# A change to a kernel

A Trainium2 kernel in Tile. Each change is traced through the code before it is run; then its result is given, and at the end why.

## The inputs

The reference program's inputs, by name, type and shape:

~~~text
x: float32 [4, 128, 64, 64]
L0_conv_pe: float32 [4096, 128]
L0_conv_norm_g: float32 [128]
L0_conv_norm_b: float32 [128]
L0_conv_conv1_w: float32 [128, 1, 3, 3]
L0_conv_conv1_b: float32 [128]
L0_conv_ca1_w: float32 [32, 128]
L0_conv_ca2_w: float32 [128, 32]
L0_conv_conv2_w: float32 [128, 1, 3, 3]
L0_conv_conv2_b: float32 [128]
L0_conv_head_w: float32 [1, 128]
L0_conv_head_b: float32 [1]
L0_conv_in_proj_w: float32 [512, 128]
L0_conv_conv1d_w: float32 [256, 4]
L0_conv_conv1d_b: float32 [256]
L0_conv_x_proj_w: float32 [40, 256]
L0_conv_dt_proj_w: float32 [256, 8]
L0_conv_dt_proj_b: float32 [256]
L0_conv_A_log: float32 [256, 16]
L0_conv_D: float32 [256]
L0_conv_out_proj_w: float32 [128, 256]
L1_attn_W_in: float32 [128, 512]
L1_attn_W_delta: float32 [256, 256]
L1_attn_W_B: float32 [256, 256]
L1_attn_W_C: float32 [256, 256]
L1_attn_W_out: float32 [256, 128]
L1_attn_A: float32 [256, 256]
L1_attn_D: float32 [256]
L1_ffn_sigma: float32 [16]
L1_ffn_phi: float32 [4096, 16]
L1_ffn_M_u: float32 [4, 3, 128, 128]
L1_ffn_M_phi_plus: float32 [4, 16, 128, 128]
L1_ffn_M_phi_minus: float32 [4, 16, 128, 128]
L1_ffn_log_weights: float32 [4]
L1_ffn_gumbel: float32 [4]
~~~

## The kernel

This version passes the check below. Parts that the changes do not touch are left out, as marked.

~~~python
from contextlib import ExitStack
import concourse.bass as bass
import concourse.tile as tile
from concourse import mybir
from concourse.masks import make_identity
from concourse._compat import with_exitstack
F32 = mybir.dt.float32
AF = mybir.ActivationFunctionType
ALU = mybir.AluOpType
PSUM = bass.MemoryType.PSUM
DRAM = bass.MemoryType.DRAM
AX = mybir.AxisListType.X
NB = 4
L = 4096
PT = 4
@with_exitstack
def layer0_front(ctx: ExitStack, tc, ident, half, w, x, xnt, permd, pqd, mud):
    nc = tc.nc
    cp = ctx.enter_context(tc.tile_pool(name="a_c", bufs=1))
    xp = ctx.enter_context(tc.tile_pool(name="a_x", bufs=1))
    sm = ctx.enter_context(tc.tile_pool(name="a_sm", bufs=2))
    pm = ctx.enter_context(tc.tile_pool(name="a_pm", bufs=6, space=PSUM))
    ps1 = ctx.enter_context(tc.tile_pool(name="a_p1", bufs=2, space=PSUM))
    def load(name, shape, src):
        t = cp.tile(shape, F32, name=name)
        nc.sync.dma_start(t, src)
        return t
    def column(name, src):
        return load(name, [src.shape[0], 1], src.unsqueeze(1))
# ... lines 30 to 37 left out
    d1 = cp.tile([128, PT, 128], F32, name="d1")
    d2 = cp.tile([128, PT, 128], F32, name="d2")
# ... lines 40 to 42 left out
    group = cp.tile([128, 32, 4], F32, name="group")
    nc.vector.memset(group, 0.25)
    nc.gpsimd.affine_select(
        out=group, in_=group, compare_op=ALU.is_ge, fill=0.0, base=0,
        pattern=[[-4, 32], [0, 4]], channel_multiplier=1,
    )
    nc.gpsimd.affine_select(
        out=group, in_=group, compare_op=ALU.is_ge, fill=0.0, base=3,
        pattern=[[4, 32], [0, 4]], channel_multiplier=-1,
    )
    ones = cp.tile([128, 128], F32, name="ones")
    nc.vector.memset(ones, 1.0)
    before = cp.tile([128, 2, 256], F32, name="before")
    nc.vector.memset(before, 1.0)
    nc.gpsimd.affine_select(
        out=before, in_=before, compare_op=ALU.is_gt, fill=0.0, base=0,
        pattern=[[128, 2], [-1, 256]], channel_multiplier=1,
    )
    index = cp.tile([128, 256], F32, name="index")
    nc.gpsimd.iota(
        index, pattern=[[1, 256]], base=0, channel_multiplier=0, allow_small_or_imprecise_dtypes=True
    )
    def bordered(name):
        t = xp.tile([128, 66, 66], F32, tag=name, name=name)
        nc.vector.memset(t[:, 0, :], 0.0)
        nc.vector.memset(t[:, 65, :], 0.0)
        nc.vector.memset(t[:, 1:65, 0:1], 0.0)
        nc.vector.memset(t[:, 1:65, 65:66], 0.0)
        return t, t[:, 1:65, 1:65]
    def conv(img, diag, taps, h, oy):
        ps = pm.tile([128, 8, 64], F32, tag="mm", name="conv")
        sum_ = sm.tile([128, 8, 64], F32, tag="conv", name="sum", bufs=3)
        for tap in range(9):
# ... lines 76 to 78 left out
            if tap < PT:
                nc.tensor.matmul(ps, diag[:, tap, :], rows, start=tap == 0, stop=tap == PT - 1)
            else:
                nc.vector.scalar_tensor_tensor(
                    sum_, rows, taps[:, tap : tap + 1], ps if tap == PT else sum_, ALU.mult, ALU.add
                )
        return sum_
    def by_patch(t, oy):
        return t.rearrange("c (py px oy ox) -> c oy py px ox", px=16, oy=4, ox=4)[:, oy]
# ... lines 88 to 90 left out
    def tokens(b):
        xs = xp.tile([128, 3 + L], F32, tag="xs", name="xs")[:, 0:L]
        nc.sync.dma_start(xs, x[b])
        yield
        st = sm.tile([128, 8, 6], F32, tag="st", name="st")
        for q in range(8):
            nc.vector.bn_stats(st[:, q, :], xs[:, bass.ts(q, 512)])
        mv = sm.tile([128, 2], F32, tag="mv", name="mv")
        nc.vector.bn_aggr(mv, st)
        yield
        gm = sm.tile([128, 1], F32, tag="gm", name="gm")
        sq = sm.tile([128, 1], F32, tag="sq", name="sq")
        same_group = group.rearrange("p a b -> p (a b)")
        gs = ps1.tile([128, 1], F32, tag="one", name="gs")
# ... lines 105 to 108 left out
        gs = ps1.tile([128, 1], F32, tag="one", name="gs")
        nc.tensor.matmul(gs, same_group, sq, start=True, stop=True)
        nc.vector.tensor_scalar(sq, gs, 1e-5, None, ALU.add)
        rs = sm.tile([128, 1], F32, tag="rs", name="rs")
        nc.gpsimd.tensor_tensor(rs, sq, half[:, 0:1], ALU.pow)
        yield
        xg, inside = bordered("xg")
# ... lines 116 to 118 left out
        xp1 = xp.tile([128, L], F32, tag="xp1", name="xp1")
# ... lines 120 to 124 left out
        x1 = xp.tile([128, 2, 16, 128], F32, tag="x1", name="x1", bufs=2)
        stx = sm.tile([128, 2, 16, 6], F32, tag="stx", name="stx")
        st1 = sm.tile([128, 2, 16, 6], F32, tag="st1", name="st1")
        mvx = sm.tile([128, 2, 16, 2], F32, tag="mvx", name="mvx")
        mv1 = sm.tile([128, 2, 16, 2], F32, tag="mv1", name="mv1")
        patches = xp1.rearrange("c (h p o) -> c h o p", h=2, o=16)
        for h in range(2):
            for oy in range(4):
                tp = pm.tile([128, 4, 128], F32, tag="mm", name="tp")
# ... lines 134 to 144 left out
        r1 = sm.tile([128, 2, 16], F32, tag="r1", name="r1")
        ve = sm.tile([128, 2, 16], F32, tag="ve", name="ve")
        nc.vector.tensor_scalar(ve, mv1[:, :, :, 1], 1e-5, None, ALU.add)
        nc.gpsimd.tensor_tensor(
            r1.rearrange("p h o -> p (h o)"), ve.rearrange("p h o -> p (h o)"), half[:, :32], ALU.pow
        )
        m1 = sm.tile([128, 2, 16], F32, tag="m1", name="m1")
        nc.vector.scalar_tensor_tensor(m1, mv1[:, :, :, 0], -1.0, r1, ALU.mult, ALU.mult)
        return xg, x1, mvx, r1, m1
    def ordered(b, xg, x1, mvx, r1, m1):
        f1, inside1 = bordered("f1")
        sums = sm.tile([128, 8], F32, tag="sums", name="sums")
# ... lines 157 to 170 left out
        mean = sm.tile([128, 1], F32, tag="mean", name="mean")
        nc.vector.tensor_reduce(mean, sums, AX, ALU.add)
        nc.vector.tensor_scalar(mean, mean, 1.0 / L, None, ALU.mult)
        hid = ps1.tile([32, 1], F32, tag="one", name="hid")
        nc.tensor.matmul(hid, ca1, mean, start=True, stop=True)
        hs = sm.tile([32, 1], F32, tag="hs", name="hs")
        nc.vector.tensor_scalar(hs, hid, 0.0, None, ALU.max)
        cap = ps1.tile([128, 1], F32, tag="one", name="cap")
        nc.tensor.matmul(cap, ca2, hs, start=True, stop=True)
        ca = sm.tile([128, 1], F32, tag="ca", name="ca")
        nc.scalar.activation(ca, cap, AF.Sigmoid)
        yield
        d2b = xp.tile([128, PT, 128], F32, tag="d2b", name="d2b")
        nc.vector.tensor_scalar(d2b, d2, ca, None, ALU.mult)
        w2b = sm.tile([128, 9], F32, tag="w2b", name="w2b")
        nc.vector.tensor_scalar(w2b, w2, ca, None, ALU.mult)
        yield
        f2 = xp.tile([128, L], F32, tag="f2", name="f2")
# ... lines 189 to 195 left out
        sc = ps1.tile([128, 2, 16], F32, tag="one", name="sc")
# ... lines 197 to 205 left out
        s1 = sm.tile([128, 2, 16], F32, tag="s1", name="s1")
        nc.scalar.activation(s1, sc, AF.Sigmoid, bias=head_b)
        s2 = sm.tile([128, 2, 16], F32, tag="s2", name="s2")
# ... lines 209 to 211 left out
        score = sm.tile([128, 2], F32, tag="score", name="score")
# ... lines 213 to 215 left out
        row = ps1.tile([128, 2, 128], F32, tag="one", name="row")
        for h in range(2):
            dg = sm.tile([128, 128], F32, tag="dg", name="dg")
            nc.vector.tensor_scalar(dg, ident, score[:, h : h + 1], None, ALU.mult)
            nc.tensor.matmul(row[:, h, :], ones, dg, start=True, stop=True)
        scores = sm.tile([128, 256], F32, tag="scores", name="scores")
        nc.vector.tensor_copy(scores, row.rearrange("p h j -> p (h j)"))
        perm = sm.tile([128, 2, 256], F32, tag="perm", name="perm")
        for h in range(2):
            more = sm.tile([128, 1], F32, tag="more", name="more")
            same = sm.tile([128, 1], F32, tag="same", name="same")
            junk = sm.tile([128, 256], F32, tag="junk", name="junk")
            mine = score[:, h : h + 1]
            nc.vector.tensor_scalar(junk, scores, mine, None, ALU.is_gt, ALU.add, accum_out=more)
            junk = sm.tile([128, 256], F32, tag="junk", name="junk")
# ... lines 231 to 236 left out
        for h in range(2):
            tp = ps1.tile([128, 2, 128], F32, tag="one", name="tp1")
            for k in range(2):
                nc.tensor.transpose(tp[:, k, :], perm[:, k, bass.ts(h, 128)], ident)
            pt = sm.tile([128, 256], F32, tag="pt", name="pt")
# ... lines 242 to 244 left out
        xn = xp.tile([128, 3 + L], F32, tag="xs", name="xn")
        nc.vector.memset(xn[:, 0:3], 0.0)
        ranked = xn[:, 3:].rearrange("c (r o) -> c o r", o=16)
        for o in range(0, 16, 2):
            ps = pm.tile([128, 2, 256], F32, tag="mm", name="ranked")
# ... lines 250 to 257 left out
    class Pieces:
        def __init__(self, pieces):
            self.pieces, self.result = pieces, None
        def go(self, n=1000):
            for _ in range(n):
                try:
                    next(self.pieces)
                except StopIteration as e:
                    self.result = self.result or e.value
                    return
    first = Pieces(tokens(0))
    first.go()
    for b in range(NB):
        rest = Pieces(ordered(b, *first.result))
        first = Pieces(tokens(b + 1)) if b + 1 < NB else Pieces(iter(()))
        first.go(1)
        for _ in range(4):
# ... lines 275 to 288 left out
NS = 16
SUB = 256
PJ = 512
@with_exitstack
def layer0_scan(ctx: ExitStack, tc, ident, w, x, xnt, permd, x2, omd, psum, following):
    nc = tc.nc
    ctx.enter_context(tc.manual_schedule())
    cp = ctx.enter_context(tc.tile_pool(name="b_c", bufs=1))
    big = ctx.enter_context(tc.tile_pool(name="b_big", bufs=2))
    sm = ctx.enter_context(tc.tile_pool(name="b_sm", bufs=1))
    wk = ctx.enter_context(tc.tile_pool(name="b_wk", bufs=3))
    dr = ctx.enter_context(tc.tile_pool(name="b_dr", bufs=2, space=DRAM))
    pa = ctx.enter_context(tc.tile_pool(name="b_pa", bufs=1, space=PSUM))
    ps_ = ctx.enter_context(tc.tile_pool(name="b_ps", bufs=1, space=PSUM))
    def load(name, shape, src):
        t = cp.tile(shape, F32, name=name)
        nc.sync.dma_start(t, src)
        return t
    def halves(name, src):
        return load(name, [128, 2], src.rearrange("(k p) -> p k", p=128))
# ... lines 309 to 318 left out
    diag = cp.tile([128, 2, 128], F32, name="diag")
    for k in range(2):
        nc.vector.tensor_scalar(diag[:, k, :], ident, dd[:, k : k + 1], None, ALU.mult)
    an = load("an", [128, 2, NS], w["A_log"].rearrange("(k p) n -> p k n", p=128))
    nc.scalar.activation(an, an, AF.Exp)
    nc.vector.tensor_scalar(an, an, -1.0, None, ALU.mult)
    ow = load("ow", [128, 2, 128], w["out_proj_w"].rearrange("(k p) c -> p k c", p=128))
    last = cp.tile([128, NS, 2], F32, name="last")
    factors = [pa.tile([128, 2, 2, SUB], F32, name=f"f{i}") for i in range(2)]
    for da in factors:
        nc.vector.memset(da[:, :, :, 0:1], 0.0)
    states = pa.tile([128, 2, 2, SUB], F32, name="states")
    def middle():
        return ps_.tile([128, 512], F32, tag="mm", name="mm")
    psum.append(middle)
    def project(b, unit, into):
        xz, dt, dx, af, bcd = into
        xin = big.tile([128, 3 + PJ], F32, tag="xin", name="xin")
        nc.sync.dma_start(xin, xnt[b][:, bass.ds(PJ * unit, 3 + PJ)])
        yield "free"
        yield "free"
        for k in range(2):
            yield "mm"
            ps = middle()
            for i in range(4):
                nc.tensor.matmul(
                    ps, taps[:, i, bass.ts(k, 128)], xin[:, bass.ds(i, PJ)], start=i == 0, stop=i == 3
                )
            yield "hold"
            yield "post"
            nc.scalar.activation(xz[:, k, :], ps, AF.Identity, bias=cb[:, k : k + 1])
        for k in range(2):
            yield "mm"
            ps = middle()
            nc.tensor.matmul(ps, win[:, bass.ts(2 + k, 128)], xin[:, 3:], start=True, stop=True)
            yield "post"
            nc.scalar.copy(xz[:, 2 + k, :], ps)
        yield "free"
        nc.scalar.activation(xz, xz, AF.Silu)
        yield "mm"
        ps = middle()
        for k in range(2):
            nc.tensor.matmul(ps[:96], xw[:, k, :], xz[:, k, :], start=k == 0, stop=k == 1)
        yield "post"
        bc = big.tile([96, PJ], F32, tag="bc", name="bc")
        nc.scalar.copy(bc, ps[:96])
        nc.sync.dma_start(bcd[0], bc[32 : 32 + NS, :])
        nc.sync.dma_start(bcd[1], bc[64 : 64 + NS, :])
        for k in range(2):
            yield "mm"
            ps = middle()
            nc.tensor.matmul(ps, dw[:, bass.ts(k, 128)], bc[0:8, :], start=True, stop=True)
            yield "post"
            nc.scalar.activation(dt[:, k, :], ps, AF.Identity, bias=db[:, k : k + 1])
        yield "free"
        nc.scalar.activation(dt, dt, AF.Softplus)
        yield "free"
        nc.gpsimd.tensor_tensor(dx, dt, xz[:, 0:2, :], ALU.mult)
        yield "free"
        yield "free"
        for i in range(PJ // SUB):
            for k in range(2):
                nc.scalar.activation(
                    af[:, i, :, k], an[:, k, :], AF.Exp, scale=dt[:, k, SUB * i : SUB * i + 1]
                )
    def output(b, unit, yg):
        yield "mm"
        ps = middle()
        for i in range(PJ // 128):
            for k in range(2):
                nc.tensor.matmul(
                    ps[:, bass.ts(i, 128)], yg[:, k, bass.ts(i, 128)], ow[:, k, :], start=k == 0, stop=k == 1
                )
        yield "post"
        ot = sm.tile([128, PJ // 128, 128], F32, tag="ot", name="ot", bufs=2)
        nc.scalar.copy(ot, ps.rearrange("p (i c) -> p i c", c=128))
        rows = omd[b].rearrange("h r o c -> (h r o) c")[bass.ts(unit, PJ)]
        nc.sync.dma_start(rows.rearrange("(i p) c -> p i c", p=128), ot)
    def put_back(b):
        def image(t, h, oy):
            return t[b].rearrange("c (y oy x) -> c y oy x", oy=4, x=64)[:, bass.ts(h, 8), oy, :]
        def load(i):
            h, oy = divmod(i, 4)
            xs = sm.tile([128, 8, 64], F32, tag="xs", name="xs", bufs=2)
            nc.sync.dma_start(xs, image(x, h, oy))
            om = sm.tile([128, 2, 4, 128], F32, tag="om", name="om", bufs=2)
            for r in range(2):
                nc.sync.dma_start(om[:, r], omd[b, r][:, bass.ts(oy, 4)])
            return xs, om
        for _ in range(3):
            yield "free"
        ahead = load(0)
        for i in range(8):
            h, oy = divmod(i, 4)
            (xs, om), ahead = ahead, load(i + 1) if i < 7 else None
            yield "free"
            yield "mm"
            ps = middle()
            for ox in range(4):
                for r in range(2):
                    nc.tensor.matmul(
                        ps[:, bass.ts(ox, 128)], om[:, r, ox, :], perm_t[:, b, r, bass.ts(h, 128)],
                        start=r == 0, stop=r == 1,
                    )
            yield "post"
            dst = xs.rearrange("c py (px ox) -> c py px ox", ox=4)
            nc.vector.tensor_tensor(
                dst, dst, ps.rearrange("c (ox py px) -> c py px ox", ox=4, px=16), ALU.add
            )
            nc.sync.dma_start(image(x2, h, oy), xs)
    units = [(b, unit) for b in range(NB) for unit in range(L // PJ)]
    pairs = NS // 2
    per = PJ // SUB * pairs
    steps = per * len(units)
    def place(j):
        return j // per, j % per // pairs, j % pairs
    def tiles():
        return (
            big.tile([128, 4, PJ], F32, tag="xz", name="xz", bufs=3),
            big.tile([128, 2, PJ], F32, tag="dt", name="dt", bufs=3),
            big.tile([128, 2, PJ], F32, tag="dx", name="dx", bufs=3),
            big.tile([128, PJ // SUB, NS, 2], F32, tag="af", name="af"),
            dr.tile([2, NS, PJ], F32, tag="bcd", name="bcd"),
        )
    def fetch(j):
        n, i, g = place(j)
        bc = wk.tile([128, 2, 2, SUB], F32, tag="bc", name="bcb", bufs=8)
        src = ready[n][4][:, 2 * g : 2 * g + 2, bass.ts(i, SUB)]
        for q in range(2):
            nc.sync.dma_start(bc[:, q], src[q].partition_broadcast(128))
        return bc
    def carry(j):
        n, i, g = place(j)
        if units[n][1] or i:
            cols = bass.ds(2 * g, NS // 2)
            af = ready[n][3]
            nc.gpsimd.tensor_tensor(af[:, i, cols, :], af[:, i, cols, :], last[:, cols, :], ALU.mult)
    def spread(j, bc):
        n, i, g = place(j)
        v = wk.tile([128, 2, 2, SUB], F32, tag="v", name="v", bufs=6)
        nc.gpsimd.tensor_tensor(
            v, ready[n][2][:, :, bass.ts(i, SUB)].unsqueeze(1).broadcast_to((128, 2, 2, SUB)),
            bc[:, 0].unsqueeze(2).broadcast_to((128, 2, 2, SUB)), ALU.mult,
        )
        if units[n][1] or i:
            nc.gpsimd.tensor_tensor(
                v[:, :, :, 0], v[:, :, :, 0], ready[n][3][:, i, 2 * g : 2 * g + 2, :], ALU.add
            )
        return v
    def lift(j):
        n, i, g = place(j)
        for a in range(2):
            for k in range(2):
                nc.scalar.activation(
                    factors[j % 2][:, a, k, 1:], ready[n][1][:, k, SUB * i + 1 : SUB * i + SUB], AF.Exp,
                    scale=an[:, k, 2 * g + a : 2 * g + a + 1],
                )
    def shared(j):
        n, i, g = place(j)
        return g in ((1, 3, 5), (1, 4))[i]
    def scan(j, v):
        n, i, g = place(j)
        flat = "p n k t -> p (n k t)"
        h = v if shared(j) else states
        nc.vector.tensor_tensor_scan(
            h.rearrange(flat), factors[j % 2].rearrange(flat), v.rearrange(flat), 0.0, ALU.mult, ALU.add
        )
        return h
    def keep(j, h):
        n, i, g = place(j)
        nc.vector.tensor_copy(last[:, 2 * g : 2 * g + 2, :], h[:, :, :, SUB - 1])
    def product(j, h, bc):
        mine = shared(j)
        p = wk.tile([128, 2, 2, SUB], F32, tag="pp" if mine else "p", name="p", bufs=2 if mine else 3)
        engine = nc.gpsimd if mine else nc.vector
        engine.tensor_tensor(p, h, bc[:, 1].unsqueeze(2).broadcast_to((128, 2, 2, SUB)), ALU.mult)
        return p
    y = {}
    def add_up(j, p):
        n, i, g = place(j)
        if g == 0:
            y[n, i] = ps_.tile([128, 2, SUB], F32, tag="y", name="y")
        t = y[n, i]
        for a in range(2):
            nc.tensor.matmul(
                t.rearrange("p k t -> p (k t)"), ident, p[:, a].rearrange("p k t -> p (k t)"),
                start=g == 0 and a == 0, stop=False, skip_group_check=True,
            )
        if g == pairs - 1:
            for k in range(2):
                nc.tensor.matmul(
                    t[:, k, :], diag[:, k, :], ready[n][0][:, k, bass.ts(i, SUB)], start=False, stop=True,
                    skip_group_check=True,
                )
    def gated(j):
        n, i, g = place(j)
        if i == 0:
            ygs[n] = big.tile([128, 2, PJ], F32, tag="yg", name="yg")
        cols = bass.ts(i, SUB)
        nc.vector.tensor_tensor(ygs[n][:, :, cols], y.pop((n, i)), ready[n][0][:, 2:4, cols], ALU.mult)
        if i == PJ // SUB - 1:
            b, unit = units[n]
            behind.append(output(b, unit, ygs.pop(n)))
            if unit == L // PJ - 1 and b < NB - 1:
                behind.append(put_back(b))
    class Work:
        def __init__(self, pieces):
            self.pieces = pieces
            self.next()
        def next(self):
            self.kind = next(self.pieces, None)
    ready, ygs, behind = {0: tiles()}, {}, []
    for _ in project(*units[0], ready[0]):
        pass
    fronts, extra, rear, holder = [], [], None, None
    ahead = [1]
    def beside(j):
        nonlocal rear, holder
        if holder:
            keep = holder.kind == "hold"
            holder.next()
            holder = holder if keep else None
        if ahead[0] < len(units) and j >= per * (ahead[0] - 1) - 9:
            ready[ahead[0]] = tiles()
            fronts.append(Work(project(*units[ahead[0]], ready[ahead[0]])))
            ahead[0] += 1
        if j == steps - 64:
            extra.append(Work(following))
        while fronts and fronts[0].kind is None:
            fronts.pop(0)
        if (rear is None or rear.kind is None) and behind:
            rear = Work(behind.pop(0))
        for work in (*fronts, rear, *extra):
            if work and work.kind == "free":
                work.next()
        for work in (*fronts, rear, *extra):
            if work and work.kind == "mm" and holder is None:
                work.next()
                holder = work
    bcs, vs, prods, states_of = {}, {}, {}, {}
    for j in range(-9, steps):
        if 0 <= j + 5 < steps:
            bcs[j + 5] = fetch(j + 5)
        if 0 <= j + 3 < steps:
            if (j + 3) % (pairs // 2) == 0:
                carry(j + 3)
            vs[j + 3] = spread(j + 3, bcs[j + 3])
        if 0 <= j + 1 < steps:
            lift(j + 1)
        if j < 0:
            beside(j)
            continue
        if j and shared(j - 1):
            prods[j - 1] = product(j - 1, states_of.pop(j - 1), bcs.pop(j - 1))
        h = scan(j, vs.pop(j))
        if j >= 2 and (j - 2) % pairs == pairs - 1:
            gated(j - 2)
        if shared(j):
            states_of[j] = h
        else:
            prods[j] = product(j, h, bcs.pop(j))
        keep(j, h)
        if j >= 3 and shared(j - 3):
            add_up(j - 3, prods.pop(j - 3))
        if j and not shared(j - 1):
            add_up(j - 1, prods.pop(j - 1))
        beside(j)
    add_up(steps - 1, prods.pop(steps - 1))
    gated(steps - 1)
    while holder or extra[0].kind or rear and rear.kind or behind:
        beside(steps)
TS = 512
NCH = L // TS
NT = TS // 128
GD = 8
VD = 4
NQ = 5
NK = 16
def spectral_weights(ctx, tc, sigma, m_u, m_plus, m_minus, log_w, gumbel, pqd, mud):
    nc = tc.nc
    cp = ctx.enter_context(tc.tile_pool(name="w_c", bufs=1))
    mp = ctx.enter_context(tc.tile_pool(name="w_m", bufs=2))
    lw = cp.tile([128, 4], F32, name="lw")
    gb = cp.tile([128, 4], F32, name="gb")
    nc.sync.dma_start(lw, log_w.partition_broadcast(128))
    nc.sync.dma_start(gb, gumbel.partition_broadcast(128))
    sig = cp.tile([128, NK], F32, name="sig")
    nc.sync.dma_start(sig, sigma.partition_broadcast(128))
    nc.vector.tensor_tensor(lw, lw, gb, ALU.add)
    top = cp.tile([128, 1], F32, name="top")
    nc.vector.tensor_reduce(top, lw, AX, ALU.max)
    nc.vector.tensor_scalar(lw, lw, top, None, ALU.subtract)
    soft = cp.tile([128, 4], F32, name="soft")
    tot = cp.tile([128, 1], F32, name="tot")
# ... lines 613 to 617 left out
    hard = cp.tile([128, 4], F32, name="hard")
    nc.vector.tensor_scalar(hard, soft, top, None, ALU.is_equal)
    seen = cp.tile([128, 1], F32, name="seen")
    free = cp.tile([128, 1], F32, name="free")
    nc.vector.tensor_copy(seen, hard[:, 0:1])
    for i in range(1, 4):
        nc.vector.tensor_scalar(free, seen, -1.0, 1.0, ALU.mult, ALU.add)
        nc.vector.tensor_tensor(hard[:, i : i + 1], hard[:, i : i + 1], free, ALU.mult)
        nc.vector.tensor_tensor(seen, seen, hard[:, i : i + 1], ALU.max)
    wt = cp.tile([128, 4], F32, name="wt")
    nc.vector.tensor_tensor(wt, hard, soft, ALU.subtract)
    nc.vector.tensor_tensor(wt, wt, soft, ALU.add)
    quarter = cp.tile([128, NK], F32, name="quarter")
    nc.vector.memset(quarter, 0.25)
    nc.gpsimd.tensor_tensor(sig, sig, quarter, ALU.pow)
    both = cp.tile([128, 4, NK], F32, name="both")
    for i in range(4):
        nc.vector.tensor_scalar(both[:, i, :], sig, wt[:, i : i + 1], None, ALU.mult)
    def branch_sums(dst, src, weight):
        for i in range(4):
            nc.scalar.activation(dst(3 - i), src(i), AF.Copy, scale=weight(i))
        for i in range(1, 4):
            nc.gpsimd.tensor_tensor(dst(3 - i), dst(3 - i), dst(4 - i), ALU.add)
    for k in range(3):
        raw = mp.tile([128, 2, 4, 128], F32, tag="raw", name="mu")[:, 0]
        nc.sync.dma_start(raw, m_u[:, k].rearrange("i d e -> d i e"))
        sums = mp.tile([128, 2, 4, 128], F32, tag="sums", name="mue")[:, 0]
        branch_sums(lambda r: sums[:, r], lambda i: raw[:, i], lambda i: wt[:, i : i + 1])
        nc.sync.dma_start(mud[:, :, k], sums)
    def fetch(k):
        raw = mp.tile([128, 2, 4, 128], F32, tag="raw", name="raw")
        nc.sync.dma_start(raw[:, 0], m_plus[:, k].rearrange("i d e -> d i e"))
        nc.sync.dma_start(raw[:, 1], m_minus[:, k].rearrange("i d e -> d i e"))
        return raw
    ahead = fetch(0)
    yield
    for k in range(NK):
        raw, ahead = ahead, fetch(k + 1) if k + 1 < NK else None
        sums = mp.tile([128, 2, 4, 128], F32, tag="sums", name="sums")
        branch_sums(lambda r: sums[:, :, r], lambda i: raw[:, :, i], lambda i: both[:, i, k : k + 1])
        pq = mp.tile([128, 2, 4, 128], F32, tag="pq", name="pq")
        nc.gpsimd.tensor_tensor(pq[:, 0], sums[:, 0], sums[:, 1], ALU.add)
        nc.gpsimd.tensor_tensor(pq[:, 1], sums[:, 0], sums[:, 1], ALU.subtract)
        for side in range(2):
            nc.sync.dma_start(pqd[k, side], pq[:, side])
        yield
def layer1_weights(nc, pool, w_in, w_delta, w_b, w_c, w_out, a_t):
    win = pool.tile([128, 512], F32, name="win")
    nc.sync.dma_start(win, w_in)
    wbd = pool.tile([128, 2, 512], F32, name="wbd")
    for t, s in ((wbd[:, :, 0:256], w_b), (wbd[:, :, 256:512], w_delta)):
        nc.sync.dma_start(t, s.rearrange("(k p) n -> p k n", p=128))
    wo = pool.tile([128, 2, 128], F32, name="wo")
    nc.sync.dma_start(wo, w_out.rearrange("(k p) n -> p k n", p=128))
    at = pool.tile([128, 2, 256], F32, name="at")
    nc.sync.dma_start(at, a_t.rearrange("(k p) d -> p k d", p=128))
    return win, wbd, w_c.rearrange("(k p) n -> p k n", p=128), wo, at
def projection(ctx, tc, ident, half, weights, x2, psum, second):
    nc = tc.nc
    first = ctx.enter_context(tc.tile_pool(name="p_1", bufs=1))
    sm = ctx.enter_context(tc.tile_pool(name="p_sm", bufs=2))
    dr = ctx.enter_context(tc.tile_pool(name="p_dr", bufs=2, space=DRAM))
    win, wbd, wc, wo, at = weights
    eps = first.tile([128, 1], F32, name="eps")
    nc.vector.memset(eps, 1e-5)
    def small():
        return sm.tile([128, 2 + TS], F32, tag="t2", name="t2", bufs=3)[:, 0:TS]
    def wide():
        return sm.tile([128, 2, TS], F32, tag="t4", name="t4", bufs=1)
    def middle():
        return psum[0]()
    def normalise(t):
        st = sm.tile([128, NT, 6], F32, tag="st", name="st")
        mv = sm.tile([128, NT, 2], F32, tag="mv", name="mv")
        for i in range(NT):
            nc.vector.bn_stats(st[:, i, :], t[:, i, :])
        for i in range(NT):
            nc.vector.bn_aggr(mv[:, i, :], st[:, i, :])
        yield "free"
        ve = sm.tile([128, NT], F32, tag="ve", name="ve")
        nc.scalar.activation(ve, mv[:, :, 1], AF.Identity, bias=eps)
        ms = sm.tile([128, NT], F32, tag="ms", name="ms")
        nc.scalar.activation(ms, mv[:, :, 0], AF.Copy, scale=-1.0)
        yield "free"
        rs = sm.tile([128, NT], F32, tag="rs", name="rs")
        nc.gpsimd.tensor_tensor(rs, ve, half[:, :NT], ALU.pow)
        nc.gpsimd.tensor_tensor(ms, ms, rs, ALU.mult)
        for _ in range(5):
            yield "free"
        for i in range(NT):
            nc.scalar.activation(
                t[:, i, :], t[:, i, :], AF.Identity, bias=ms[:, i : i + 1], scale=rs[:, i : i + 1]
            )
    def set_of(pool):
        return [pool.tile(shape, F32, name=name) for name, shape in (
            ("u", [128, 2, TS]), ("c", [128, 2, TS]), ("vf", [128, 2, 256]),
        )]
    af = first.tile([128, 2, 256], F32, name="af")
    sets = [set_of(first)]
    def tiles(n):
        if n and len(sets) < 2:
            sets.append(set_of(second[0]))
        u, c, vf = sets[n % 2]
        gate = dr.tile([128, 2, TS], F32, tag="gate", name="gate")
        delta = dr.tile([256, TS], F32, tag="delta", name="delta")
        return u, c, gate, delta, af, vf
    def project(b, ch, into):
        u, c, gate, delta, af, vf = into
        xq = small()
        nc.sync.dma_start(xq, x2[b][:, bass.ts(ch, TS)])
# ... lines 728 to 733 left out
        nc.scalar.copy(tr, tp)
        yield "free"
        tr = tr.rearrange("p (i c) -> p i c", i=NT)
        yield from normalise(tr)
# ... lines 738 to 745 left out
        for j in range(2):
# ... lines 747 to 750 left out
            nc.scalar.copy(z[:, j, :], ps)
        yield "free"
        nc.scalar.activation(z, z, AF.Silu)
        nc.sync.dma_start(gate, z)
# ... lines 755 to 770 left out
        for j in range(2):
# ... lines 772 to 793 left out
            for h in range(2):
                nc.vector.tensor_tensor(af[:, h, bass.ts(j, 128)], ps[:, 0:128], at[:, h, bass.ts(j, 128)], ALU.mult)
        yield "free"
        nc.scalar.activation(af, af, AF.Exp)
    return sm, small, wide, middle, normalise, tiles, project
@with_exitstack
def layer1(ctx: ExitStack, tc, ident, weights, work, psum, second, phi, pqd, mud, x, omd, permd, first, x2, x3, out):
    nc = tc.nc
    ctx.enter_context(tc.manual_schedule())
    wp = ctx.enter_context(tc.tile_pool(name="s_w", bufs=1))
    big = ctx.enter_context(tc.tile_pool(name="s_big", bufs=1))
    wk = ctx.enter_context(tc.tile_pool(name="s_wk", bufs=2))
    sp = ctx.enter_context(tc.tile_pool(name="s_sp", bufs=3))
    dr = ctx.enter_context(tc.tile_pool(name="s_dr", bufs=2, space=DRAM))
    pa = ctx.enter_context(tc.tile_pool(name="s_pa", bufs=1, space=PSUM))
    pm = ctx.enter_context(tc.tile_pool(name="s_pm", bufs=1, space=PSUM))
    pc = ctx.enter_context(tc.tile_pool(name="s_pc", bufs=2, space=PSUM))
    pf = ctx.enter_context(tc.tile_pool(name="s_pf", bufs=1, space=PSUM))
    sm, small, wide, middle, normalise, tiles, project = work
    psum[0] = lambda: pm.tile([128, TS], F32, tag="mm", name="mm")
    second.append(big)
    wo, at = weights[3:]
    flip = wp.tile([128, 128], F32, name="flip")
    nc.vector.memset(flip, 0.0)
    nc.gpsimd.affine_select(
        out=flip, in_=flip, compare_op=ALU.not_equal, fill=1.0, base=-127, pattern=[[1, 128]],
        channel_multiplier=1,
    )
    halos = [wp.tile([128, 2], F32, name=f"halo{i}") for i in range(2)]
    lasts = [wp.tile([128, 2, 256], F32, name=f"last{i}") for i in range(2)]
    factors = [pa.tile([128, 2, TS], F32, name=f"da{i}") for i in range(2)]
    for da in factors:
        nc.vector.memset(da[:, :, 0:1], 0.0)
    def put_back():
        b = NB - 1
        image = lambda t, h, oy: t[b].rearrange("c (y oy x) -> c y oy x", oy=4, x=64)[:, bass.ts(h, 8), oy, :]
        for h in range(2):
            for oy in range(4):
                om = wide().rearrange("p r (i c) -> p r i c", i=4)
                for r in range(2):
                    nc.sync.dma_start(om[:, r], omd[b, r][:, bass.ts(oy, 4)])
                perm = small()[:, 0:256].rearrange("p (r j) -> p r j", r=2)
                nc.sync.dma_start(perm, permd[:, b, :, bass.ts(h, 128)])
                xs = small().rearrange("c (py x) -> c py x", x=64)
                nc.sync.dma_start(xs, image(x, h, oy))
                yield "mm"
                ps = middle()
                for ox in range(4):
                    for r in range(2):
                        nc.tensor.matmul(
                            ps[:, bass.ts(ox, 128)], om[:, r, ox, :], perm[:, r, :], start=r == 0, stop=r == 1
                        )
                yield "post"
                dst = xs.rearrange("c py (px ox) -> c py px ox", ox=4)
                nc.vector.tensor_tensor(
                    dst, dst, ps.rearrange("c (ox py px) -> c py px ox", ox=4, px=16), ALU.add
                )
                nc.sync.dma_start(image(x2, h, oy), xs)
    tokens = {}
    def output(b, ch, yt, gate):
# ... lines 854 to 879 left out
        nc.scalar.copy(tk, tp)
        yield "free"
        yield from normalise(tk.rearrange("p (i c) -> p i c", i=NT))
        yield "mm"
        if ch % 2 == 0:
            tokens[b, ch // 2] = sp.tile([128, 2, 4, 128], F32, tag="tok", name="tok", bufs=6)
# ... lines 886 to 897 left out
        ut = sm.tile([128, 2 + TS], F32, tag="t2", name="ut", bufs=3)
        nc.scalar.copy(ut[:, 2:].rearrange("p (a q) -> p q a", q=2), up.rearrange("p (q a) -> p q a", q=2))
        if ch:
            nc.scalar.copy(ut[:, 0:2], halos[b % 2])
        else:
            nc.scalar.activation(ut[:, 0:2], ident[:, 0:2], AF.Copy, scale=0.0)
        nc.scalar.copy(halos[b % 2], ut[:, TS:])
# ... lines 905 to 922 left out
    partial = dr.tile([2, 4, 2, 128, TS], F32, name="partial", bufs=1)
    def block(b, blk):
        if b < NB - 2:
            tasks = [(b, blk, range(blk + 1), False, True)]
        else:
            tasks = (
                [(b, 0, [0], False, True), (b, 2, [0], False, False), (b, 3, [0], False, False)],
                [(b, 1, [0, 1], False, True), (b, 2, [1], True, False), (b, 3, [1], True, False)],
                [(b, 2, [2], True, True), (b, 3, [2], True, False)],
                [(b, 3, [3], True, True)],
            )[blk]
        add([(b, blk, [(src, range(4)) for src in srcs], *rest) for b, blk, srcs, *rest in tasks])
    def add(tasks):
        for task in tasks:
            queue.extend(
                (task, r, k, side, n)
                for r in range(2) for k in range(NK) for side in range(2) for n in range(len(task[2]))
            )
    def load(i):
        (b, blk, sources, _, _), r, k, side, which = queue[i]
        src = sources[which][0]
        if which == 0:
            segs = (0, 2) if blk == 0 else (min(blk + 1, 3), 1)
            pq = sp.tile([128, 2, 128], F32, tag="pq", name="pq", bufs=4)
            nc.sync.dma_start(pq[:, 0 : segs[1]], pqd[k, side][:, bass.ds(*segs)])
            mats[i] = pq
        lo = max(0, 512 * (blk - src) - 384)
        width = 896 if src < blk else 512
        strip = sp.tile([128, 896], F32, tag="strip", name="strip")
        start = (NK + k) * row + r if side else k * row + 1
        nc.sync.dma_start(strip[:, :width], bass.AP(phi.tensor, start + lo, [[1, 128], [1, width]]))
        strips[i] = strip, lo
    def products():
        issued = i = 0
        waiting = None
        fin = None
        xo = sofar = None
        def finish(item):
            nonlocal fin, xo, sofar
            (b, blk, sources, partly, full), r, k, side, pq, u = item
            first = 128 * sources[0][1][0] if sources[0][0] == blk else 0
            for job in [j for j in later if j[1] is u]:
                later.remove(job)
                job[2]()
            begin, end = (k, side) == (0, 0), (k, side) == (NK - 1, 1)
            cost = TS - first
            if begin:
# ... lines 970 to 972 left out
                fin = pf.tile([128, TS], F32, tag="fin", name="fin")
                if full and r == 0:
                    xo = sp.tile([128, 2 * TS], F32, tag="xo", name="xo", bufs=1)
                    nc.sync.dma_start(xo, x3[b][:, bass.ts(blk, 2 * TS)])
            for n, (c0, w) in enumerate([(0, 256), (256, 256)] if blk == 0 else [(first, TS - first)]):
                nc.tensor.matmul(
                    fin[:, bass.ds(c0, w)], pq[:, n, :], u[:, bass.ds(c0, w)],
                    start=begin and n == 0, stop=end and not partly, skip_group_check=True,
                )
            if partly and (k, side) == (NK - 1, 0):
                sofar = sp.tile([128, TS], F32, tag="conved", name="sofar")
                nc.sync.dma_start(sofar, partial[b % 2, blk, r])
            if end and partly:
                nc.tensor.matmul(fin, ident, sofar, start=False, stop=True, skip_group_check=True)
                cost += TS
            if end:
                f, o = fin, xo
                def add():
                    if full:
                        dst = o.rearrange("p (a q) -> p q a", q=2)[:, r, :]
                        nc.vector.tensor_tensor(dst, dst, f, ALU.add)
                        if r:
                            nc.sync.dma_start(out[b][:, bass.ts(blk, 2 * TS)], o)
                    else:
                        t = sp.tile([128, TS], F32, tag="conved", name="sum")
                        nc.scalar.copy(t, f)
                        nc.sync.dma_start(partial[b % 2, blk, r], t)
                later.append((now[0] + 3, "sum", add))
            return cost
        while True:
            if i >= len(queue):
                if waiting and now[0] >= waiting[1] + 3:
                    item, waiting = waiting[0], None
                    yield finish(item)
                else:
                    yield 0
                if i < len(queue):
                    start = now[0] + 5
                    while now[0] < start:
                        while issued < min(len(queue), i + 3):
                            load(issued)
                            issued += 1
                        yield 0
                continue
            while issued < len(queue) and issued < i + 3:
                load(issued)
                issued += 1
            task, r, k, side, which = queue[i]
            b, blk, sources = task[:3]
            src, js = sources[which]
            final = which == len(sources) - 1
            if which == 0:
                pq = mats.pop(i)
                ps = pc.tile([128, TS], F32, tag="conv", name="conv")
            strip, lo = strips.pop(i)
            tok = tokens[b, src]
            for j in js:
                skip = 128 * j if src == blk else 0
                c0 = 512 * (blk - src) - 128 * j + skip
                nc.tensor.matmul(
                    ps[:, skip:], tok[:, 1 - r if side else r, j, :], strip[:, bass.ds(c0 - lo, TS - skip)],
                    start=which == 0 and j == js[0], stop=final and j == js[-1],
                )
                if j < js[-1]:
                    yield TS - skip
            i += 1
            if final:
                u = sp.tile([128, TS], F32, tag="conved", name="conved")
                cols = bass.ds(first := 128 * js[0] if src == blk else 0, TS - first)
                def empty(u=u, ps=ps, cols=cols):
                    nc.scalar.copy(u[:, cols], ps[:, cols])
                later.append((now[0] + 1, u, empty))
                before, waiting = waiting, ((task, r, k, side, pq, u), now[0] + 1)
                yield TS - skip
                if before:
                    yield finish(before[0])
            else:
                yield TS - skip
    def fetch(d, ready):
        dl = wk.tile([128, VD, TS], F32, tag="dlb", name="dlb", bufs=3)
        nc.sync.dma_start(dl, ready[3][bass.ds(d, VD), :].partition_broadcast(128))
        return dl
    def carry(b, ch, d, ready):
        af, vf = ready[4:]
        last = lasts[b % 2]
        cols = bass.ds(d, 128)
        if ch:
            nc.gpsimd.tensor_tensor(af[:, :, cols], af[:, :, cols], last[:, :, cols], ALU.mult)
            nc.gpsimd.tensor_tensor(vf[:, :, cols], vf[:, :, cols], af[:, :, cols], ALU.add)
    def spread(q, d, dl, ready):
        nc.gpsimd.tensor_tensor(
            ring[:, q % NQ, :, :, 1:], ready[0][:, :, 1:].unsqueeze(1).broadcast_to((128, VD, 2, TS - 1)),
            dl[:, :, 1:].unsqueeze(2).broadcast_to((128, VD, 2, TS - 1)), ALU.mult,
        )
    def begin(q, d, ready):
        nc.scalar.copy(
            ring[:, q % NQ, :, :, 0], ready[5][:, :, bass.ds(d, VD)].rearrange("p h d -> p d h")
        )
    def lift(d, da, dl):
        for h in range(2):
            nc.scalar.activation(da[:, h, 1:], dl[:, d % VD, 1:], AF.Exp, scale=at[:, h, d : d + 1])
    def scan(k, da):
        v = ring[:, k // VD % NQ, k % VD].rearrange("p h t -> p (h t)")
        nc.vector.tensor_tensor_scan(v, da.rearrange("p h t -> p (h t)"), v, 0.0, ALU.mult, ALU.add)
    def group(q):
        first, second = (q % NQ, (q + 1) % NQ)
        ap = ring[:, first]
        steps = [list(x) for x in ap.ap]
        size = VD * 2 * TS
        def moving(h, t0, n):
            return bass.AP(
                ap.tensor, ap.offset + h * TS + t0,
                [steps[0], [(second - first) * size, 2], [2 * TS, VD], [1, n]],
            )
        return moving
    def contract(q, c, g, last):
        yd = dr.tile([130, NT, 32, GD], F32, tag="yd", name="yd", bufs=12)
        yp = {}
        moving = group(q)
        def products(i):
            if i % 2 == 0:
                yp[i // 2] = pm.tile([128, 2, GD, 32], F32, tag="mm", name="yp")
            for h in range(2):
                for p in range(4):
                    t = bass.ds(128 * i + 32 * p, 32)
                    nc.tensor.matmul(
                        yp[i // 2][bass.ts(p, 32), i % 2], c[:, h, t], moving(h, 128 * i + 32 * p, 32),
                        start=h == 0, stop=h == 1,
                    )
        def put(j):
            ye = wk.tile([128, 2, 32, GD], F32, tag="ye", name="ye")
            nc.scalar.copy(ye, yp[j].rearrange("p i d t -> p i t d"))
            nc.sync.dma_start(yd[0:128, 2 * j : 2 * j + 2], ye)
        def carried():
            if last is not None:
                for n in range(GD // VD):
                    nc.scalar.copy(
                        last[:, :, bass.ds(g * GD + n * VD, VD)].rearrange("p h d -> p d h"),
                        ring[:, (q + n) % NQ, :, :, TS - 1],
                    )
        def take(yt):
            flat = yd.rearrange("p i t d -> (p i t d)")
            for q in range(4):
                rows = flat[bass.ds(32 * q * NT * 32 * GD, 32 * (NT * 32 + 1) * GD)]
                rows = rows.rearrange("(r x) -> r x", r=32)[:, 0 : NT * 32 * GD].rearrange(
                    "r (i y) -> r i y", i=NT
                )[:, :, 0:GD]
                nc.sync.dma_start(yt[bass.ts(q, 32), :, bass.ts(g, GD)], rows)
# ... lines 1121 to 1124 left out
    def due():
        for job in [j for j in later if j[0] <= now[0]]:
            later.remove(job)
            job[2]()
    parts = [(b, ch) for b in range(NB - 2) for ch in range(NCH)]
    parts += [(b, ch) for ch in range(NCH) for b in (NB - 2, NB - 1)]
    ready = {0: first}
    dls = {}
    ring = wk.tile([128, NQ, VD, 2, TS], F32, name="ring", bufs=1)
    steps = 256 * len(parts)
    pieces = []
    side, kind = None, None
    spectral, credit = products(), 0
    def beside(n):
        if n:
            yield from output(*parts[n - 1], done.pop(n - 1), ready.pop(n - 1)[2])
        else:
            yield from put_back()
        if n + 1 < len(parts):
            ready[n + 1] = tiles(n + 1)
            yield from project(*parts[n + 1], ready[n + 1])
    done, takes = {}, []
    def fetch_y(n, d):
        for _ in range(2):
            if takes and takes[0][0] <= n - 1 or d >= 6 * GD and len(takes) > 1:
                m, take = takes.pop(0)
                if m not in done:
                    done[m] = big.tile([128, NT, 256], F32, tag="yt", name="yt", bufs=1)
                take(done[m])
    for k in range(-12, steps):
        now[0] = k
        j = k + 10
        if 0 <= j < steps and j % 128 == 0:
            carry(*parts[j // 256], j % 256, ready[j // 256])
        j = k + 6
        if 0 <= j < steps and j % VD == 0:
            spread(j // VD, j % 256, dls[j // VD], ready[j // 256])
        j = k + 1
        if 0 <= j < steps:
            lift(j % 256, factors[j % 2], dls[j // VD])
        j = k + 10
        if 0 <= j < steps and j % VD == 0:
            dls[j // VD] = fetch(j % 256, ready[j // 256])
        j = k + 2
        if 0 <= j < steps and j % VD == 0:
            begin(j // VD, j % 256, ready[j // 256])
        if k < 0:
            continue
# ... lines 1173 to 1175 left out
        if pieces:
            pieces.pop(0)()
        scan(k, factors[k % 2])
        if d % GD == GD - 1:
            more, take = contract((k - GD + 1) // VD, ready[n][1], d // GD, lasts[b % 2] if ch + 1 < NCH else None)
            pieces += more
            takes.append((n, take))
        if d == GD:
            side = beside(n)
            kind = next(side, None)
        at_step = d % GD
        if kind == "free" or (kind == "mm" and at_step == 6) or (kind == "post" and at_step == 7):
            kind = next(side, None)
        if at_step == GD - 1:
            fetch_y(n, d)
        pace = 1.4 if n < 2 * NCH else 1.7
        credit = min(credit + pace * TS, pace * TS)
        while credit > 0:
            cost = next(spectral)
            if cost == 0:
                break
            credit -= cost
    for piece in pieces:
        piece()
    while takes:
        fetch_y(len(parts), 0)
    idle = 0
    def go_on():
        nonlocal idle
        now[0] += 1
        due()
        idle = 0 if next(spectral) else idle + 1
# ... lines 1208 to 1214 left out
def conv_attn_hybrid(ctx: ExitStack, tc, w, out):
    nc = tc.nc
    const = ctx.enter_context(tc.tile_pool(name="const", bufs=1))
    dram = ctx.enter_context(tc.tile_pool(name="dram", bufs=1, space=DRAM))
    ident = const.tile([128, 128], F32, name="ident")
    make_identity(nc, ident)
    half = const.tile([128, 32], F32, name="half")
    nc.vector.memset(half, -0.5)
    x2 = dram.tile([NB, 128, L], F32, name="x2")
    x3 = dram.tile([NB, 128, L], F32, name="x3")
    x = w["x"]
    xnt = dram.tile([NB, 128, 3 + L], F32, name="xnt")
    pqd = dram.tile([NK, 2, 128, 4, 128], F32, name="pqd")
    mud = dram.tile([128, 4, 3, 128], F32, name="mud")
    permd = dram.tile([128, NB, 2, 256], F32, name="permd")
    omd = dram.tile([NB, 2, 128, 16, 128], F32, name="omd")
    layer0_front(tc, ident, half, w, x, xnt, permd, pqd, mud)
    pool = ctx.enter_context(tc.tile_pool(name="weights", bufs=1))
    weights = layer1_weights(nc, pool, *(w[k] for k in ("W_in", "W_delta", "W_B", "W_C", "W_out", "A")))
    psum, second = [], []
    work = projection(ctx, tc, ident, half, weights, x2, psum, second)
# ... lines 1236 to 1249 left out
    for to, of, n in ((0, 0, 8), (32, 8, NS), (64, 8 + NS, NS)):
# ... lines 1251 to 1260 left out
def kernel(**inputs):
# ... lines 1262 to 1265 left out
    args = {
        k: nc.dram_tensor(f"in_{k}", v.shape, mybir.dt.from_np(v.dtype), kind="ExternalInput").ap()
        for k, v in w.items()
    }
    out = nc.dram_tensor("out", (NB, 128, L), F32, kind="ExternalOutput").ap()
# ... lines 1271 to 1275 left out
~~~

## The check

Each version is built for the chip and then run in the instruction-level simulator with its race detector on. The run must end, and the outputs must be finite and agree with the reference within bounds. A version can fail by a data race, a semaphore race, a deadlock, NaN or inf, wrong values, a read of memory that it has not written, or a refusal by the build. The simulator fills memory that was never written with NaN and refuses most reads of bytes that still belong to an earlier tile. Tile gives a tile its slot at its first write; tiles of one tag take their slots in the order in which the code first writes them, while other ready work may be reordered; a deadlock over slots is found when the kernel is built.

## Change 1, to the kernel above

~~~diff
--- before.py
+++ after.py
@@ -412,6 +412,7 @@
             h, oy = divmod(i, 4)
             (xs, om), ahead = ahead, load(i + 1) if i < 7 else None
             yield "free"
+            yield "free"
             yield "mm"
             ps = middle()
             for ox in range(4):
@@ -437,8 +438,8 @@
             big.tile([128, 4, PJ], F32, tag="xz", name="xz", bufs=3),
             big.tile([128, 2, PJ], F32, tag="dt", name="dt", bufs=3),
             big.tile([128, 2, PJ], F32, tag="dx", name="dx", bufs=3),
-            big.tile([128, PJ // SUB, NS, 2], F32, tag="af", name="af"),
-            dr.tile([2, NS, PJ], F32, tag="bcd", name="bcd"),
+            big.tile([128, PJ // SUB, NS, 2], F32, tag="af", name="af", bufs=3),
+            dr.tile([2, NS, PJ], F32, tag="bcd", name="bcd", bufs=3),
         )
     def fetch(j):
         n, i, g = place(j)
@@ -486,7 +487,8 @@
         return h
     def keep(j, h):
         n, i, g = place(j)
-        nc.vector.tensor_copy(last[:, 2 * g : 2 * g + 2, :], h[:, :, :, SUB - 1])
+        engine = nc.gpsimd if shared(j) else nc.vector
+        engine.tensor_copy(last[:, 2 * g : 2 * g + 2, :], h[:, :, :, SUB - 1])
     def product(j, h, bc):
         mine = shared(j)
         p = wk.tile([128, 2, 2, SUB], F32, tag="pp" if mine else "p", name="p", bufs=2 if mine else 3)
@@ -520,25 +522,25 @@
             b, unit = units[n]
             behind.append(output(b, unit, ygs.pop(n)))
             if unit == L // PJ - 1 and b < NB - 1:
-                behind.append(put_back(b))
+                backs.append(put_back(b))
     class Work:
         def __init__(self, pieces):
             self.pieces = pieces
             self.next()
         def next(self):
             self.kind = next(self.pieces, None)
-    ready, ygs, behind = {0: tiles()}, {}, []
+    ready, ygs, behind, backs = {0: tiles()}, {}, [], []
     for _ in project(*units[0], ready[0]):
         pass
-    fronts, extra, rear, holder = [], [], None, None
+    fronts, extra, rear, back, holder = [], [], None, None, None
     ahead = [1]
     def beside(j):
-        nonlocal rear, holder
+        nonlocal rear, back, holder
         if holder:
             keep = holder.kind == "hold"
             holder.next()
             holder = holder if keep else None
-        if ahead[0] < len(units) and j >= per * (ahead[0] - 1) - 9:
+        if ahead[0] < len(units) and j >= per * (ahead[0] - 1) - 13:
             ready[ahead[0]] = tiles()
             fronts.append(Work(project(*units[ahead[0]], ready[ahead[0]])))
             ahead[0] += 1
@@ -548,10 +550,12 @@
             fronts.pop(0)
         if (rear is None or rear.kind is None) and behind:
             rear = Work(behind.pop(0))
-        for work in (*fronts, rear, *extra):
+        if (back is None or back.kind is None) and backs:
+            back = Work(backs.pop(0))
+        for work in (*fronts, rear, back, *extra):
             if work and work.kind == "free":
                 work.next()
-        for work in (*fronts, rear, *extra):
+        for work in (*fronts, rear, back, *extra):
             if work and work.kind == "mm" and holder is None:
                 work.next()
                 holder = work
@@ -569,15 +573,17 @@
             beside(j)
             continue
         if j and shared(j - 1):
-            prods[j - 1] = product(j - 1, states_of.pop(j - 1), bcs.pop(j - 1))
+            h = states_of.pop(j - 1)
+            keep(j - 1, h)
+            prods[j - 1] = product(j - 1, h, bcs.pop(j - 1))
         h = scan(j, vs.pop(j))
-        if j >= 2 and (j - 2) % pairs == pairs - 1:
-            gated(j - 2)
         if shared(j):
             states_of[j] = h
         else:
             prods[j] = product(j, h, bcs.pop(j))
-        keep(j, h)
+            keep(j, h)
+        if j >= 2 and (j - 2) % pairs == pairs - 1:
+            gated(j - 2)
         if j >= 3 and shared(j - 3):
             add_up(j - 3, prods.pop(j - 3))
         if j and not shared(j - 1):
@@ -585,7 +591,7 @@
         beside(j)
     add_up(steps - 1, prods.pop(steps - 1))
     gated(steps - 1)
-    while holder or extra[0].kind or rear and rear.kind or behind:
+    while holder or extra[0].kind or rear and rear.kind or behind or back and back.kind or backs:
         beside(steps)
 TS = 512
 NCH = L // TS
~~~

### Trace

1. The diff in order.
 - `put_back` gains one `yield "free"` per image piece.
 - Tags "af" (SBUF) and "bcd" (DRAM) go from the pool's `bufs=2` to `bufs=3`.
 - `keep` picks gpsimd for shared steps, vector otherwise. It writes `last` and reads `h`.
 - `put_back` goes to a new list `backs`, run by a new worker `back` beside `rear`. Both use the one PSUM slot "mm".
 - Each front starts at `per*(ahead-1) - 13` instead of -9. This moves the writes of xin, xz, bc, dt, dx, af and bcd.
 - The main loop does `keep(j - 1, h)` for a shared step one iteration late. The non-shared `keep` stays in its own iteration, and `gated` moves after it.
 - The drain condition adds `back` and `backs`.

2. Operand legality of `keep` on gpsimd. GpSimd cannot touch PSUM (the Trainium skill, PSUM page), and `states` is a PSUM tile. `h = v if shared(j) else states`, and `v` comes from `wk`, which is SBUF. `engine = nc.gpsimd if shared(j)` uses the same predicate, so gpsimd sees `v` and `last`, both SBUF. Steps with `states` stay on vector. Legal.

3. Does the delayed keep still come before the carry that needs it? `carry(jc)` runs for jc divisible by 4, in iteration jc-3. It reads `last` for pairs g..g+3, written for steps jc-8..jc-5. Shared steps in a unit are 1, 3, 5 (i=0) and 9, 12 (i=1).
 - Step 3: kept in iteration 4, and `carry(8)` is issued in iteration 5. This is the tightest case, with one iteration to spare.
 - Step 5: kept in 6, `carry(12)` in 9.
 - Step 9: kept in 10, `carry(16)` in 13.
 - Step 12: kept in 13, `carry(20)` in 17.
 In the other direction, `keep(8)` comes in iteration 8, after `carry(8)` in 5. A late value never replaces one still wanted.

4. Is there a cross-engine hazard on `last` and `v`? `keep(j-1)` on gpsimd follows the vector scan that wrote v, and Tile draws that edge. Vector keeps of the neighbouring steps write other columns (2g..2g+1); where both engines keep the same pair, as pair 3 at steps 3 and 11, Tile draws the edge. Two Pool instructions in sequence, keep then carry, use the same 128 partitions, so of what keep wrote each core reads only its own part, and Tile draws an edge between the two as well. The skill's GPSIMD warning concerns partitions of a different core. Slot life: v has 6 slots, so v(j+3), written in iteration j, needs no more than v(j-3) and the older ones released, and these are last read in iteration j-2 at the latest. Nothing stale.

5. Names. `h = states_of.pop(j - 1)` is followed by `h = scan(...)` before later use. The local `keep = holder.kind == "hold"` lives inside `beside` only, so the function name in the loop is intact. Step `steps-1` has g=7, which is never shared, so its keep and product occur in the loop. `states` is read by product and keep before the next scan, all in one iteration.

6. `gated` moved. Tag "y" has one slot. For step 7, `add_up(5)` and `add_up(7)` are issued in iteration 8, and `gated(7)` in iteration 9. The next first write of y is `add_up(8)`, also iteration 9, at the bottom under `not shared(j - 1)`. Gated still stands above both add_up calls, so y is read before the slot is taken again.

7. The earlier front. Unit n now starts at beside(16n-29). Calls counted from 0:
 - call 0: xin load and two free stages;
 - call 1: conv matmuls, kind "hold";
 - call 2: "post";
 - call 3: activation and second conv;
 - call 5: second activation and first win matmul;
 - calls 6 and 7: the copies, Silu, then the xw matmul;
 - call 8: bc and both bcd DMAs;
 - calls 9 and 10: dt and Softplus;
 - call 11: dx;
 - call 13: af.
 So bcd is written at 16n-21 against a first fetch at 16n-5. Af is written at 16n-16 against a first carry at 16n-3. Unit 1 starts at -9 and ends at 4, with bcd at -1 against fetch(16) in iteration 11. Last, unit 31 starts at 467 and finishes at 480, before carry at 493.

8. Does the earlier front overwrite live tiles? With three slots unit n takes those of n-3, whose last step is 16n-33. Gated reads its xz at 16n-31, two iterations before the start at 16n-29. For unit 3: start 19, first xz write 22, `gated(15)` at 17. Dt, dx, af and bcd of n-3 were last used earlier still. With only 2 slots af would be written at 16n-16, against unit n-2's last spread at 16n-20; the third slot loosens it. The bc and xin tags keep 2 slots. Front n ends at 16n-16 and n+1 begins at 16n-13; only units 1 and 2 touch at all (3 and 4), which two slots hold.

9. Can two workers now hold the one "mm" bank? `holder is None` guards each entry. A holder's reading stage is issued at the top of a later call, before any other `middle()`. With `back` added the tuple is only longer. A non-front worker takes the bank only when no front asks and gives it up at the next call, so fronts are hardly delayed. The margins of step 7 are 11 or more calls.

10. Does `put_back(b)` now read `omd` before the last `output`? Both are appended in iteration J=16n+17, n=8b+7. This was formerly ordered by one list, so it needs numbers.
 - Front n+2 started at 16n+3 and its call 13 falls at 16n+16; front n+3 starts at 16n+19. No front wants "mm" at J. The previous output ran at 16n+1 and 16n+2, the previous put_back ended long before, and `extra` begins at 448, after the last J of 385.
 - beside(J): rear becomes the output, kind "mm". Back is created at its first free and moved to its second. Rear runs its matmuls and becomes holder.
 - beside(J+1): `holder.next()` comes first and issues `nc.sync.dma_start(... ot)` into omd. Back then moves to its third free.
 - beside(J+2): back issues `load(0)`, reading omd[b, r].
 The write is issued one call earlier than the read. A skill page says the DMA queue alone does not order completion, but omd is a Tile DRAM tile, so Tile makes the read wait on the write. This holds for b = 0, 1, 2 (J = 129, 257, 385).

11. Slots inside `put_back`. `load(i+1)` is issued after piece i-1's add and store, so two slots of "xs" and "om" suffice; the extra free changes only spacing. Each piece takes about three calls, so put_back(2) finishes near 410 to 430, before `following` starts.

12. Space: af is 2*16*2*4 = 256 bytes per partition, one more slot. The total cannot be formed, since constants and `following` tiles are partly left out. PSUM is unchanged at 2+2+2 for f0, f1 and states, plus 1+1 for mm and y, which is 8 banks.

13. Drain. After the loop, `while` adds `back and back.kind or backs`, so no put_back is dropped. All slot waits point to instructions issued earlier, so no cycle appears.

14. Weighing. No fault was found. The riskiest new access is `load(0)` of put_back on `omd`, closed by `holder.next()` at the top of `beside`, which issues the output's store one call before the third free is passed. Next is `keep(3)` against `carry(8)`, with one iteration to spare. The unseen remainder is the 256-byte growth and the left-out lines of `projection`. The forecast is a pass.

Verdict before the run: it passes the check (chance of passing: 90 in 100).

### Result

The version passed the check.

## Why change 1 passed

A near version deadlocked:

~~~text
DeadlockException: Deadlock detected!
Tile yg_6603 (needed by I-6604, InstTensorTensor from kernel.py::520) is waiting for a slot of tag 'yg' (without tag= or offset=, a tile's tag is its name) of pool 'b_big' (bufs=2); all of that tag's slots are held by yg_5857, yg_6235.
Tile y_6605 (needed by I-6606, InstMatmult from kernel.py::505) is waiting for a slot of tag 'y' (without tag= or offset=, a tile's tag is its name) of pool 'b_ps' (bufs=1); all of that tag's slots are held by y_6427.
If the tiles on a line above must be live at the same time, raise bufs= for their tag or give some of them another tag.
  line 1275, in kernel: with tile.TileContext(nc) as tc:
~~~

From that version to this one:

~~~diff
--- before.py
+++ after.py
@@ -523,5 +523,5 @@
             behind.append(output(b, unit, ygs.pop(n)))
             if unit == L // PJ - 1 and b < NB - 1:
-                behind.append(put_back(b))
+                backs.append(put_back(b))
     class Work:
         def __init__(self, pieces):
@@ -530,11 +530,11 @@
         def next(self):
             self.kind = next(self.pieces, None)
-    ready, ygs, behind = {0: tiles()}, {}, []
+    ready, ygs, behind, backs = {0: tiles()}, {}, [], []
     for _ in project(*units[0], ready[0]):
         pass
-    fronts, extra, rear, holder = [], [], None, None
+    fronts, extra, rear, back, holder = [], [], None, None, None
     ahead = [1]
     def beside(j):
-        nonlocal rear, holder
+        nonlocal rear, back, holder
         if holder:
             keep = holder.kind == "hold"
@@ -551,8 +551,10 @@
         if (rear is None or rear.kind is None) and behind:
             rear = Work(behind.pop(0))
-        for work in (*fronts, rear, *extra):
+        if (back is None or back.kind is None) and backs:
+            back = Work(backs.pop(0))
+        for work in (*fronts, rear, back, *extra):
             if work and work.kind == "free":
                 work.next()
-        for work in (*fronts, rear, *extra):
+        for work in (*fronts, rear, back, *extra):
             if work and work.kind == "mm" and holder is None:
                 work.next()
@@ -590,5 +592,5 @@
     add_up(steps - 1, prods.pop(steps - 1))
     gated(steps - 1)
-    while holder or extra[0].kind or rear and rear.kind or behind:
+    while holder or extra[0].kind or rear and rear.kind or behind or back and back.kind or backs:
         beside(steps)
 TS = 512
~~~

The place most easily broken is tag "yg", with two slots. Unit n+3's first `gated` write needs the slot of unit n+1's tile, so `output(n+1)` must be issued before it.

Count from J=16n+17, where unit n is the last of its image. The near version kept `behind.append(put_back(b))`, so `put_back` occupied `rear`. Fronts stand first in the tuple and take "mm" at J+3..J+11, J+19..J+27 and J+35..J+43. With two frees per piece, the eight pieces get the bank at J+12, 14, 16, 18, 28, 30, 32, 34. `output(n+1)`, queued at J+16, becomes `rear` at J+35 and issues its matmuls at J+44. `gated` for n+3 comes at J+40. This matches yg_6603 waiting while yg_5857 and yg_6235 hold both slots; that they are n+1 and n+2 is likely. y_6605 waits behind it, since y_6427 awaits that same `gated`.

`backs.append(put_back(b))` with `(*fronts, rear, back, *extra)` lets `output(n+1)` take the bank at J+16, ahead of `back`.

The starting kernel had one free per piece and later fronts: `put_back` ended at J+21 and `output(n+1)` ran then (hand count, not run). The deciding rule comes from Tile: a slot frees only after its tile's last reader, and under `tc.manual_schedule()` each engine issues its instructions in the order written.

The trace in hindsight. The forecast was right, but no step tested "yg". Step 13 disposed of slot deadlock with "All slot waits point to instructions issued earlier", true here yet uncounted. Step 9 came nearest, seeing that fronts go first, without asking how long `output` could wait. Step 9 is false in "The margins of step 7 are 11 or more calls": unit 1 writes af in beside(4) and `carry(16)` reads it in iteration 13, which is nine; the order still holds. Step 10 settled the `omd` order correctly.

Step 11 is false in "Each piece takes about three calls": uncontended it is two, and with fronts and `rear` the matmul calls are J+12, 14, 17, 28, 30, 33, 44, 46. "near 410 to 430" should be 432 for J=385, still before 448.

The pass settles the 256-byte growth left open in step 12 and finds no fault from the left-out lines of `projection`. Step 4's view of the Pool pair is not settled for a chip.

To carry over. When cooperative workers share one bank and a stage is added or a start moved, count the calls until each queued reader issues, and compare with the step that next writes a tile of its tag beyond `bufs`.
